# A change to a kernel

A Trainium2 kernel in Tile. Each change is traced through the code before it is run; then its result is given, and at the end why.

## The inputs

From the reference program:

~~~python
kernel_name = 'mk_gnn_ffn_d1_gnn_r8_1ae234'
~~~

The reference program's inputs, by name, type and shape:

~~~text
x: float32 [6250, 512]
src: int32 [100000]
dst: int32 [100000]
edge_attr_8: float32 [100000, 8]
L0_gnn_Wq: float32 [512, 512]
L0_gnn_bq: float32 [512]
L0_gnn_Wk: float32 [512, 512]
L0_gnn_bk: float32 [512]
L0_gnn_Wv: float32 [512, 512]
L0_gnn_bv: float32 [512]
L0_gnn_Wo: float32 [512, 512]
L0_gnn_bo: float32 [512]
L0_ffn_Wa: float32 [3, 160, 160]
L0_ffn_ba: float32 [3, 160]
L0_ffn_Ws: float32 [3, 160, 160]
L0_ffn_bs: float32 [3, 160]
~~~

## The kernel

This version passes the check below. Parts that the changes do not touch are left out, as marked.

~~~python
import math
from contextlib import ExitStack
import concourse.bass as bass
import concourse.tile as tile
from concourse import mybir
from concourse.ap import dram_disjoint_views
from concourse._compat import with_exitstack
F32 = mybir.dt.float32
I32 = mybir.dt.int32
AF = mybir.ActivationFunctionType
OP = mybir.AluOpType
AX = mybir.AxisListType
ET = mybir.EngineType
PSUM = bass.MemoryType.PSUM
DRAM = bass.MemoryType.DRAM
P = 128
# ... lines 17 to 19 left out
LOB = 17
OFF = 2048
LOM = (1 << LOB) - 1
ROW = 9
GB = 4
TK = 256
LA = 6
CAP = [34] + [25, 24, 23, 22, 21, 21, 20, 20, 20, 19, 19, 19] + [18] * 5 + [17] * 4 + [16] * 5 \
    + [15] * 5 + [14] * 4 + [13] * 4 + [12] * 3 + [11] * 3 + [10, 9, 8]
PART = 12
CG = 16
# ... lines 31 to 34 left out
):
    nc = tc.nc
    N, D = x.shape
    E = src.shape[0]
    H = edge_attr.shape[1]
    DK = D // H
    KC = D // P
    GE = Wa.shape[1]
    assert D == 512 and H == 8 and GE == 160
    NB = -(-N // P)
    NP = NB * P
    CE = -(-E // P)
    REM = E - (P - 1) * CE
    LO = 1024
# ... lines 49 to 52 left out
    LASTR = N - (NB - 1) * P
    const = ctx.enter_context(tc.tile_pool(name="const", bufs=1))
    dram = ctx.enter_context(tc.tile_pool(name="dram", bufs=1, space=DRAM))
    def ctile(shape, name, dt=F32, pool=const):
        return pool.tile(shape, dt, tag=name, name=name)
    iota_i = ctile([P, P], "iota_i", I32)
    nc.gpsimd.iota(iota_i, pattern=[[1, P]], base=0, channel_multiplier=0)
    part_i = ctile([P, 1], "part_i", I32)
    nc.gpsimd.iota(part_i, pattern=[[0, 1]], base=0, channel_multiplier=1)
    iota = ctile([P, P], "iota")
    nc.vector.tensor_copy(iota, iota_i)
    part = ctile([P, 1], "part")
    nc.vector.tensor_copy(part, part_i)
    ident = ctile([P, P], "ident")
    nc.vector.tensor_scalar(ident, iota, part, None, op0=OP.is_equal)
# ... lines 68 to 70 left out
    xx_d = ctile([NP, 2 * D], "xx_d", pool=dram)
# ... lines 72 to 77 left out
    nid = ctile([P, NB], "nid", I32)
# ... lines 79 to 81 left out
    def gather(dst_t, table, idx):
        nc.gpsimd.indirect_dma_start(
            out=dst_t, out_offset=None, in_=table,
            in_offset=bass.IndirectOffsetOnAxis(ap=idx, axis=0))
# ... lines 86 to 108 left out
    nc.gpsimd.iota(wgt_i, pattern=[[0, 4], [-1, 16]], base=16, channel_multiplier=0)
# ... lines 110 to 121 left out
    def sort_all(bufs, nh, nl, sgn, alt, psum, tick):
# ... lines 123 to 136 left out
        for d in range(1, nh.bit_length()):
            for j0 in range(0, nj, 4):
                j1 = min(j0 + 4, nj)
                pt = psum.tile([P, 4 * P], F32, tag="st", name="st")
# ... lines 141 to 153 left out
            for j0 in range(0, nj, 4):
                j1 = min(j0 + 4, nj)
                pt = psum.tile([P, 4 * P], F32, tag="st", name="st")
                for j in range(j0, j1):
                    nc.tensor.transpose(pt[:nh, (j - j0) * P:(j - j0 + 1) * P],
                                        hv[cur][:, j * nh:(j + 1) * nh], ident)
                nc.vector.tensor_copy(lv[1 - cur][:, j0 * P:j1 * P], pt[:nh, :(j1 - j0) * P])
# ... lines 161 to 165 left out
                tick()
        return lv[cur]
    with tc.tile_pool(name="sort", bufs=1, side="right") as sp, \
            tc.tile_pool(name="node", bufs=1, side="right") as wp, \
# ... lines 170 to 192 stand in the diff
        alt = ctile([P, 1], "alt", pool=sp)
        nc.vector.tensor_scalar(alt, alt_i, -2.0, 1.0, op0=OP.mult, op1=OP.add)
        gray = ctile([P, P], "gray", I32, pool=sp)
        nc.vector.tensor_scalar(gray, iota_i, 1, None, op0=OP.logical_shift_right)
        nc.vector.tensor_tensor(gray, gray, iota_i, op=OP.bitwise_xor)
        sgn = ctile([P, 7, P], "sgn", pool=sp)
        bit = ctile([P, 7, P], "bit", I32, pool=sp)
# ... lines 200 to 202 left out
        nc.vector.tensor_scalar(sgn, bit, -2.0, 1.0, op0=OP.mult, op1=OP.add)
        SG = 7
        NG = -(-NB // SG)
        xts = {}
        mean, rstd, shft = [ctile([P, NG * SG], nm, pool=wp) for nm in ("mean", "rstd", "shft")]
        if NB * P > N:
            nc.gpsimd.memset(rstd, 1.0)
            nc.gpsimd.memset(mean, 0.0)
        def nrows(b):
            return min(P, N - b * P)
        def load_x(b):
            xts[b] = np2.tile([P, D], F32, tag="xt", name="xt", bufs=3 * SG)
            nc.sync.dma_start(xts[b][:nrows(b)], x[b * P:b * P + nrows(b)])
        for b in range(SG):
            load_x(b)
# ... lines 218 to 234 stand in the diff
            g0, g1 = g * SG, min(g * SG + SG, NB)
            nc.scalar.activation(rstd[:, g0:g1], rstd[:, g0:g1], AF.Sqrt, bias=eps, scale=1.0 / D)
        def group_rstd(g):
            g0, g1 = g * SG, min(g * SG + SG, NB)
            nc.vector.reciprocal(rstd[:, g0:g1], rstd[:, g0:g1])
            nc.vector.tensor_tensor(shft[:, g0:g1], mean[:, g0:g1], rstd[:, g0:g1], op=OP.mult)
# ... lines 241 to 247 stand in the diff
        def turn(b, xn):
            r = nrows(b)
            pt = nps.tile([P, KC, P], F32, tag="tr", name="tr")
            for c in range(KC):
                nc.tensor.transpose(pt[:, c, :r], xn[:r, c * P:(c + 1) * P], ident[:r, :r])
            xnT = np2.tile([P, KC, P], F32, tag="xnT", name="xnT", bufs=3)
            nc.scalar.copy(xnT[:, :, :r], pt[:, :, :r])
            return xnT
        def node_work():
            xn, xnT = {}, {}
            group_rstd(0)
            for b in range(3):
                xn[b] = norm(b)
            xnT[0] = turn(0, xn.pop(0))
            yield
            seen = SG
            loaded = 2 * SG
            for b in range(NB):
                r = nrows(b)
# ... lines 267 to 273 stand in the diff
                        nc.tensor.matmul(pm[:r], xnT[b][:, c, :r], wkv[nm_][:, c, :],
                                         start=(c == 0), stop=(i == 1 and c == KC - 1))
                        if c < KC - 1 or i == 0:
                            yield
                    if i == 0:
                        nc.tensor.matmul(pm[:r], row1[:, :r], bkr, start=False, stop=True)
                        yield
                    nc.scalar.copy(kvt[:r, i * D:(i + 1) * D], pm[:r])
                nc.sync.dma_start(kv_d[b * P:b * P + r], kvt[:r])
                del xnT[b]
                if b + 3 < NB:
                    xn[b + 3] = norm(b + 3)
                for _ in range(3 if seen < b + 2 * SG else 1):
                    if seen < NB:
                        stats(seen)
                        if seen % SG == SG - 1 or seen == NB - 1:
                            group_sd(seen // SG)
# ... lines 291 to 293 left out
                            loaded += 1
                if b == 3:
                    group_rstd(1)
                elif (b + 6) % SG == 0 and 2 <= (b + 6) // SG < NG:
# ... lines 298 to 310 stand in the diff
                nc.gpsimd.memset(dt_, 0)
            nc.sync.dma_start(bt[:P - 1, :c1 - c0], full[:, c0:c1])
            nc.sync.dma_start(dt_[:P - 1, :c1 - c0], dfull[:, c0:c1])
            if last:
                r0 = (P - 1) * CE + c0
                nc.sync.dma_start(bt[P - 1:, :last], edge_attr[r0:r0 + last].rearrange(
                    "(p c) h -> p c h", p=1))
                nc.sync.dma_start(dt_[P - 1:, :last], dst[r0:r0 + last].rearrange(
# ... lines 319 to 325 stand in the diff
        def other_work():
            zr = ctile([P, 2 * D], "zr", pool=wp)
            nc.gpsimd.memset(zr, 0.0)
            if N < NP:
                nc.sync.dma_start(xx_d[N:], zr[:NP - N])
            nc.sync.dma_start(rec_d[0:1, :], zr[0:1, :ROW])
            yield
            chunks = list(range(0, CE, CB))
            cur = load_edges(chunks[0])
            for i in range(6):
# ... lines 336 to 354 stand in the diff
            nc.sync.dma_start(bvt, on_all(bv, 0, D))
            nc.sync.dma_start(bqr, bq.rearrange("(o n) -> o n", o=1))
            nc.sync.dma_start(bor, bo.rearrange("(o n) -> o n", o=1))
            wns = [load_step(s, w) for s, w in enumerate((Wa, Ws))]
            for s, (w, b_) in enumerate(((Wa, ba), (Ws, bs))):
                for p_ in range(2):
                    c = 2 * s + p_
                    cl = slice(c * R2, (c + 1) * R2)
                    with nc.allow_non_contiguous_dma(reason="a few columns of small matrices"):
                        for f0, col in ((0, 0), (2, 35)):
                            fr = slice(4 * p_ + f0, 4 * p_ + f0 + 2)
# ... lines 366 to 371 left out
                        nc.sync.dma_start(w2[cl, NC4, 2 * c:2 * c + 2], wc[P:])
                        for l, bt in ((0, b0), (1, b1)):
                            bc = b_[l].rearrange("(p n) -> p n", n=1)
                            nc.sync.dma_start(bt[:, c:c + 1], bc[:P])
# ... lines 376 to 382 stand in the diff
                for ic, (i0, ni) in enumerate(((0, P), (P, R2))):
                    nc.tensor.transpose(pt[ic][:ni, :P], wn[:, 0, i0:i0 + ni], ident)
                    nc.tensor.transpose(pt[ic][:ni, P:GE], wn[:R2, 1, i0:i0 + ni], ident[:R2, :R2])
                nc.scalar.copy(w1mm[s], pt[0][:, :P])
                for p_ in range(2):
                    c = 2 * s + p_
                    cl = slice(c * R2, (c + 1) * R2)
                    nc.scalar.copy(w1ml[c][:, cl], pt[0][:, P:GE])
                    nc.scalar.copy(w1lm[c][cl, :], pt[1][:R2, :P])
                    nc.scalar.copy(w1ll[cl, cl], pt[1][:R2, P:GE])
                yield
        for b in range(SG):
            stats(b)
        group_sd(0)
        nodes, others = node_work(), other_work()
        count = [0]
        def tick(units=1.2, other=True):
            count[0] += 1
            if count[0] > 12:
                a, b = int((count[0] - 1) * units), int(count[0] * units)
                for _ in range(b - a):
                    next(nodes, None)
            if other and count[0] % 3 == 0:
# ... lines 406 to 411 stand in the diff
        nc.vector.tensor_copy(F0, F0i)
        dg = ctile([P, P], "dg", pool=sp)
        nc.vector.tensor_scalar(dg, ident, F0, None, op0=OP.mult)
        ones = ctile([P, P], "ones", pool=sp)
        nc.gpsimd.memset(ones, 1.0)
        pF = sps.tile([P, 4 * P], F32, tag="st", name="pF")
        nc.tensor.matmul(pF[:, :P], ones, dg, start=True, stop=True)
        Fr = ctile([P, P], "Fr", pool=sp)
        nc.vector.tensor_copy(Fr, pF[:, :P])
        nn_i = ctile([P, NB], "nn_i", I32, pool=sp)
        nc.gpsimd.iota(nn_i, pattern=[[P, NB]], base=OFF, channel_multiplier=1)
        nn = ctile([P, NB], "nn", pool=sp)
        nc.vector.tensor_copy(nn, nn_i)
        skey = ctile([P, NB], "skey", I32, pool=sp)
        nc.vector.tensor_scalar(skey, nn_i, LOB, None, op0=OP.logical_shift_left)
# ... lines 427 to 433 stand in the diff
        nc.vector.tensor_scalar(rowf, rowf, -1.0, 0.0, op0=OP.add, op1=OP.max)
        row_i = ctile([P, NB], "row_i", I32, pool=sp)
        nc.vector.tensor_copy(row_i, rowf)
# ... lines 437 to 443 stand in the diff
            tick(1.3)
        Pn = ctile([P, 64], "Pn", pool=sp)
        nc.gpsimd.memset(Pn, float(E + NP))
        nc.vector.scalar_tensor_tensor(Pn[:, :NB], rowf, float(LO), cnt, op0=OP.mult, op1=OP.add)
        pP = sps.tile([P, 4 * P], F32, tag="st", name="pP")
        nc.tensor.transpose(pP[:64, :P], Pn, ident)
        nc.tensor.transpose(pP[:NB, P:P + 1], Pn[0:1, 1:NB + 1], ident[0:1, 0:1])
        PT = ctile([64, P + 1], "PT", pool=sp)
        nc.vector.tensor_copy(PT[:, :P], pP[:64, :P])
        nc.vector.tensor_copy(PT[:NB, P:], pP[:NB, P:P + 1])
        dgT = ctile([64, P], "dgT", pool=sp)
        nc.vector.tensor_tensor(dgT[:NB], PT[:NB, 1:], PT[:NB, :P], op=OP.subtract)
        nc.vector.tensor_scalar(dgT[:NB], dgT[:NB], -1.0, None, op0=OP.add)
        dgT_i = ctile([64, P], "dgT_i", I32, pool=sp)
        nc.vector.tensor_copy(dgT_i[:NB], dgT[:NB])
        nc.sync.dma_start(deg_d.rearrange("(b p) -> b p", p=P), dgT_i[:NB])
        k2 = [ctile([P, P], f"k2{i}", pool=sp) for i in range(2)]
        nc.vector.memset(k2[0], float(64 * (LOM + 1)))
        nc.vector.tensor_scalar(dgT[:NB], dgT[:NB], 63.0, -1.0, op0=OP.min, op1=OP.mult)
        nc.vector.tensor_scalar(dgT[:NB], dgT[:NB], 63.0, float(LOM + 1), op0=OP.add, op1=OP.mult)
        nc.vector.tensor_tensor(k2[0][:NB], dgT[:NB], PT[:NB, :P], op=OP.add)
        srt2 = sort_all(k2, 64, P, sgn, alt, sps, lambda: tick(0.3))
        pT = sps.tile([P, 4 * P], F32, tag="st", name="pT")
        nc.tensor.transpose(pT[:, :64], srt2, ident[:64, :64])
        pk_i = ctile([P, 64], "pk_i", I32, pool=sp)
# ... lines 469 to 471 left out
        cap = ctile([1, NB], "cap", pool=sp)
        for c in sorted(set(CAP)):
            bl = [b for b in range(NB) if CAP[b] == c]
            nc.gpsimd.memset(cap[:, bl[0]:bl[-1] + 1], float(c))
        dm_i = ctile([1, NB], "dm_i", I32, pool=sp)
        nc.vector.tensor_scalar(dm_i, pk_i[0:1, :NB], LOB, None, op0=OP.logical_shift_right)
        dm = ctile([1, NB], "dm", pool=sp)
        nc.vector.tensor_scalar(dm, dm_i, -1.0, 63.0, op0=OP.mult, op1=OP.add)
        ov = ctile([1, 1], "ov", pool=sp)
# ... lines 481 to 492 stand in the diff
        kgi = kg.bitcast(I32)
        fl = ap_.tile([P, first + C], I32, tag="fl" + t, name="fl", bufs=min(nbuf, 2))
        nc.vector.tensor_scalar(fl, kgi, LOB, None, op0=OP.logical_shift_right)
        if ids is not None:
            nc.vector.tensor_copy(f0, fl[:, 0:1])
            nc.vector.tensor_scalar(ids, fl[:, 0:1], float(-OFF), None, op0=OP.add)
        neg = ap_.tile([P, C], F32, tag="neg" + t, name="neg", bufs=nbuf)
        nc.vector.tensor_scalar(neg, fl[:, first:], f0, NEG, op0=OP.not_equal, op1=OP.mult)
        eid = ap_.tile([P, C], I32, tag="eid" + t, name="eid", bufs=nbuf)
        nc.vector.tensor_scalar(eid, kgi[:, first:], LOM, None, op0=OP.bitwise_and)
        return neg, eid
    def softmax(lg, rec, neg, m0, den0):
        n = lg.shape[1]
        nc.vector.scalar_tensor_tensor(lg, lg, SCALE, rec[:, :, 1:], op0=OP.mult, op1=OP.add)
        nc.vector.tensor_tensor(lg, lg, neg[:, :, None].to_broadcast([P, n, H]), op=OP.add)
        m = ap_.tile([P, H], F32, tag="m", name="m", bufs=3)
        nc.vector.tensor_reduce(m, lg.rearrange("p c h -> p h c"), AX.X, OP.max)
        if m0 is None:
# ... lines 511 to 513 left out
        nc.vector.tensor_tensor(lg, lg, m[:, None, :].to_broadcast([P, n, H]), op=OP.subtract)
        nc.scalar.activation(lg, lg, AF.Exp)
        den = ap_.tile([P, H], F32, tag="den", name="den", bufs=3)
        nc.vector.tensor_reduce(den, lg.rearrange("p c h -> p h c"), AX.X, OP.add)
        cor = None
        if m0 is not None:
            cor = ap_.tile([P, H], F32, tag="cor", name="cor")
            nc.vector.tensor_tensor(cor, m0, m, op=OP.subtract)
            nc.scalar.activation(cor, cor, AF.Exp)
            nc.vector.tensor_tensor(den0, den0, cor, op=OP.mult)
            nc.vector.tensor_tensor(den, den, den0, op=OP.add)
        return m, den, cor
    def heads(t):
        return t.rearrange("p (h d) -> p h d", h=H)
    def add_to(y, p_y, cor):
        nc.vector.tensor_tensor(y, y, cor[:, :, None].to_broadcast([P, H, DK]), op=OP.mult)
        nc.vector.tensor_tensor(y, y, heads(p_y), op=OP.add)
    def divide(y, sums, den):
        some = ap_.tile([P, 1], F32, tag="some", name="some")
        nc.vector.tensor_scalar(some, den[:, 0:1], 0.5, None, op0=OP.is_gt)
        nc.vector.tensor_scalar(den, den, 0.5, None, op0=OP.max)
        nc.vector.reciprocal(den, den)
        nc.vector.tensor_tensor(
            y, sums, den[:, :, None].to_broadcast([P, H, DK]), op=OP.mult)
        nc.vector.scalar_tensor_tensor(y, heads(bvt), some, y, op0=OP.mult, op1=OP.add)
    def scatter(dst_t, src_t, idx, rows):
# ... lines 540 to 558 stand in the diff
        nc.vector.tensor_reduce(
            dot[:, s:s + n, :], k.rearrange("p s (h d) -> p s h d", h=H), AX.X, OP.add)
    def weigh(kvt, n, p, s, on_act):
        v = kvt[:, :n, D:].rearrange("p s (h d) -> p s h d", h=H)
        if on_act:
            for i in range(n):
                for h in range(H):
                    nc.scalar.mul(v[:, i, h], v[:, i, h], p[:, s + i, h:h + 1])
# ... lines 567 to 590 stand in the diff
                                       op0=OP.mult, op1=OP.mult)
        s1 = o2.tile([P, GB], F32, tag="s1", name="s1", bufs=2)
        nc.vector.tensor_scalar(s1[:, :n], sd[:, :n], 1.0, None, op0=OP.add)
        xn = o2.tile([P, GB, P], F32, tag="xn", name="xn")
# ... lines 595 to 603 stand in the diff
            op0=OP.is_gt, op1=OP.mult)
        nm = o2.tile([P, GB, 4], F32, tag="nm", name="nm")
        nc.vector.tensor_reduce(
            nm[:, :n], sc[:, :n].rearrange("p j (q k) -> p j q k", q=4), AX.X, OP.max)
        nz = o2.tile([P, GB, 4], F32, tag="nz", name="nz")
        nc.vector.tensor_scalar(nz[:, :n], nm[:, :n], 0.0, None, op0=OP.is_gt)
        nc.vector.tensor_scalar(nm[:, :n], nm[:, :n], -1.0, 16.0, op0=OP.mult, op1=OP.add)
        ft = o2.tile([P, GB, 2, 4], F32, tag="ft", name="ft")
        nc.vector.tensor_tensor(
            ft[:, :n, :, 0:2], nm[:, :n].rearrange("p j (f a) -> p j a f", f=2),
# ... lines 614 to 626 stand in the diff
            h1 = o2.tile([P, NC4 + 1, TK], F32, tag="h1", name="h1")
            for c in range(NC4 + 1):
                pm = ops.tile([P, D], F32, tag="mm", name="pm3")
                nc.tensor.matmul(pm[:, :nt], w0[:, c * P:(c + 1) * P], fT[:, t0:t1],
# ... lines 631 to 636 stand in the diff
                    terms = [(w1mm[c // 2], c), (w1lm[c], NC4)]
                else:
                    terms = [(w1ml[k], k) for k in range(NC4)] + [(w1ll, NC4)]
                pm = ops.tile([P, D], F32, tag="mm", name="pm4")
                for i, (w, k) in enumerate(terms):
                    nc.tensor.matmul(pm[:, :nt], w, h1[:, k, :nt],
# ... lines 643 to 657 stand in the diff
        nc.vector.tensor_tensor(
            md[:, :n], fl[:, :n, 1:3], fl[:, :n, 0:1].to_broadcast([P, n, 2]), op=OP.mult)
        na = o2.tile([P, GB], F32, tag="na", name="na")
        nc.vector.tensor_scalar(na[:, :n], fl[:, :n, 1], -1.0, 1.0, op0=OP.mult, op1=OP.add)
        nc.vector.tensor_tensor(md[:, :n, 1], md[:, :n, 1], na[:, :n], op=OP.mult)
        ac = o2.tile([P, GB], F32, tag="ac", name="ac")
        nc.vector.tensor_tensor(ac[:, :n], md[:, :n, 0], md[:, :n, 1], op=OP.add)
        ys = o2.tile([P, GB, 2, 4], F32, tag="ys", name="ys")
        nc.vector.tensor_tensor(
            ys[:, :n].rearrange("p j s k -> p j (s k)"),
            py[:, :n].rearrange("p j s k -> p j (s k)"),
            b2.rearrange("p c k -> p (c k)")[:, None, :].to_broadcast([P, n, 8]), op=OP.add)
        nc.vector.tensor_tensor(
            ys[:, :n], ys[:, :n], md[:, :n, :, None].to_broadcast([P, n, 2, 4]), op=OP.mult)
        yr = o2.tile([P, GB, 2, 2], F32, tag="yr", name="yr")
        nc.vector.tensor_tensor(
            yr[:, :n].rearrange("p j a k -> p j (a k)"), ys[:, :n, 0], ys[:, :n, 1], op=OP.add)
        de = o2.tile([P, GB, 33], F32, tag="de", name="de")
        nc.vector.scalar_tensor_tensor(
            de[:, :n, 32], yr[:, :n, 1, 1], 0.5, ac[:, :n], op0=OP.is_gt, op1=OP.mult)
        dg = o2.tile([P, GB, 2], F32, tag="dg", name="dg")
        nc.vector.tensor_scalar(
            dg[:, :n], yr[:, :n, :, 0], 0.0, 15.0, op0=OP.max, op1=OP.min)
        nc.vector.tensor_scalar(dg[:, :n], dg[:, :n], 8388608.0, None, op0=OP.add)
        nc.vector.tensor_scalar(dg[:, :n], dg[:, :n], -8388608.0, None, op0=OP.add)
        d16 = de[:, :n, :32].rearrange("p j (a k) -> p j a k", a=2)
        nc.vector.tensor_tensor(
            d16, iota[:, None, None, :16].to_broadcast([P, n, 2, 16]),
            dg[:, :n, :, None].to_broadcast([P, n, 2, 16]), op=OP.is_equal)
        nc.vector.scalar_tensor_tensor(
            de[:, :n, :32], de[:, :n, :32], 2.0, ac[:, :n, None].to_broadcast([P, n, 32]),
            op0=OP.mult, op1=OP.mult)
        nc.vector.tensor_tensor(
            x1[:, :n, 128:161], x1[:, :n, 128:161], de[:, :n], op=OP.add)
    views = dram_disjoint_views(out, NB)
    st = {}
    def fetch_keys(b):
        C = CAP[b]
# ... lines 696 to 739 stand in the diff
                dot = ap_.tile([P, n_, H], F32, tag="dot", name="dot", bufs=2)
                kvs = []
                for s in range(s0, s1, 2):
                    n = min(2, s1 - s)
                    kvt = kvp.tile([P, 2, 2 * D], F32, tag="kv", name="kv")
                    for k in range(n):
                        gather(kvt[:, k, :], kv_d, rec[:, s + k, 0:1].bitcast(I32))
# ... lines 747 to 787 stand in the diff
    def general(b, rows):
        pc = o2.tile([P, 1], I32, tag="g_pc", name="pc")
        with nc.allow_non_contiguous_dma(reason="a column of a small table"):
            nc.sync.dma_start(pc, pos_d.rearrange("(b p) -> p b", p=P)[:, b])
        k0 = o2.tile([P, 1], F32, tag="g_k0", name="k0")
        gather(k0, words, pc)
        f_i = o2.tile([P, 1], I32, tag="g_f", name="f_i")
        nc.vector.tensor_scalar(f_i, k0.bitcast(I32), LOB, None, op0=OP.logical_shift_right)
        f0 = o2.tile([P, 1], F32, tag="g_f0", name="f0")
        nc.vector.tensor_copy(f0, f_i)
        ids = o2.tile([P, 1], I32, tag="g_id", name="ids")
        nc.vector.tensor_scalar(ids, f_i, float(-OFF), None, op0=OP.add)
        dg_i = o2.tile([P, 1], I32, tag="g_dg", name="dg_i")
        gather(dg_i, deg_d.rearrange("(m n) -> m n", n=1), ids)
        dg_f = o2.tile([P, 1], F32, tag="g_df", name="dg_f")
        nc.vector.tensor_copy(dg_f, dg_i)
        pt = ops.tile([P, D], F32, tag="tr", name="ptg")
        nc.tensor.transpose(pt[0:1, :P], dg_f, ident)
        nr = o2.tile([1, 1], F32, tag="g_nr", name="nr")
        nc.vector.tensor_reduce(nr, pt[0:1, :P], AX.X, OP.max)
# ... lines 808 to 816 stand in the diff
        nc.vector.memset(m, FLOOR)
        den = o2.tile([P, H], F32, tag="g_d", name="den")
        nc.vector.memset(den, 0.0)
        rounds = nc.values_load(
            nr_i[0:1, 0:1], min_val=1, max_val=-(-E // CG),
            skip_runtime_bounds_check_because="no node has more edges than there are")
        with tc.For_i(0, rounds, 1):
            nc.vector.tensor_scalar(pc, pc, 1.0, float(NK - CG), op0=OP.add, op1=OP.min)
            kg = ap_.tile([P, CG], F32, tag="kg", name="kgg", bufs=2)
            gather(kg, words, pc)
            nc.vector.tensor_scalar(pc, pc, float(CG - 1), None, op0=OP.add)
            neg, eid = decode(kg, 0, CG, f0, "", LA + 2)
            rec = ap_.tile([P, CG, ROW], F32, tag="rec", name="recg", bufs=LA + 2)
            for s in range(CG):
                gather(rec[:, s, :], rec_d, eid[:, s:s + 1])
            dot = ap_.tile([P, CG, H], F32, tag="dot", name="dotg", bufs=2)
            kvs = []
            for s in range(0, CG, 2):
                kvt = kvp.tile([P, 2, 2 * D], F32, tag="kv", name="kvg")
                for i in range(2):
                    gather(kvt[:, i, :], kv_d, rec[:, s + i, 0:1].bitcast(I32))
                kvs.append((kvt, 2, s))
                dots(kvt, 2, q, dot, s)
            mx, dx, cor = softmax(dot, rec, neg, m, den)
            nc.vector.tensor_copy(m, mx)
            nc.vector.tensor_copy(den, dx)
            p_y = ops.tile([P, D], F32, tag="p_y", name="p_yg")
            for kvt, n, s in kvs:
                weigh(kvt, n, dot, s, False)
                for j in range(n):
                    nc.tensor.matmul(p_y, ident, kvt[:, j, D:], start=(s + j == 0),
                                     stop=(s + j == CG - 1))
# ... lines 849 to 857 stand in the diff
        general(slice(NB - 1, NB), LASTR)
_INS = ['x', 'src', 'dst', 'edge_attr_8', 'L0_gnn_Wq', 'L0_gnn_bq', 'L0_gnn_Wk', 'L0_gnn_bk', 'L0_gnn_Wv',
        'L0_gnn_bv', 'L0_gnn_Wo', 'L0_gnn_bo', 'L0_ffn_Wa', 'L0_ffn_ba', 'L0_ffn_Ws', 'L0_ffn_bs']
def kernel(**inputs):
# ... lines 862 to 868 left out
    for name in _INS:
        a = _np.ascontiguousarray(inputs[name])
        arrays[f"in_{name}_dram"] = a
        args.append(nc.dram_tensor(f"in_{name}_dram", a.shape, _mybir.dt.from_np(a.dtype), kind="ExternalInput").ap())
    shape = inputs["x"].shape
    args.append(nc.dram_tensor("out_0_dram", shape, _mybir.dt.float32, kind="ExternalOutput").ap())
# ... lines 875 to 878 left out
~~~

## The check

Each version is built for the chip and then run in the instruction-level simulator with its race detector on. The run must end, and the outputs must be finite and agree with the reference within bounds. A version can fail by a data race, a semaphore race, a deadlock, NaN or inf, wrong values, a read of memory that it has not written, or a refusal by the build. The simulator fills memory that was never written with NaN and refuses most reads of bytes that still belong to an earlier tile. Tile gives a tile its slot at its first write; tiles of one tag take their slots in the order in which the code first writes them, while other ready work may be reordered; a deadlock over slots is found when the kernel is built.

## Change 1, to the kernel above

~~~diff
--- before.py
+++ after.py
@@ -170,23 +170,29 @@
             tc.tile_pool(name="node2", bufs=2, side="right") as np2, \
             tc.tile_pool(name="sps", bufs=2, space=PSUM) as sps, \
             tc.tile_pool(name="nps", bufs=2, space=PSUM) as nps, \
-            tc.manual_schedule(engines={ET.PE, ET.Activation, ET.DVE, ET.Pool}):
+            ExitStack() as ctx2, \
+            tc.manual_schedule(engines={ET.PE, ET.Activation, ET.DVE, ET.Pool, ET.SP}):
         key = [ctile([P, LO], f"key{i}", pool=sp) for i in range(2)]
         ki = key[0].bitcast(I32)
         src_i = ctile([P, LO], "src_i", I32, pool=sp)
         nc.sync.dma_start(src_i[:P - 1, :CE], src[:(P - 1) * CE].rearrange("(p c) -> p c", c=CE))
-        nc.sync.dma_start(src_i[P - 1:, :REM], src[(P - 1) * CE:].rearrange("(p c) -> p c", p=1))
-        if REM < CE:
-            pad = ctile([1, CE - REM], "pad", I32, pool=sp)
-            nc.gpsimd.memset(pad, NP)
-            nc.scalar.dma_start(src_i[P - 1:, REM:CE], pad)
+        nc.sync.dma_start(src_i[P - 1:, :CE], src[E - CE:].rearrange("(p c) -> p c", p=1))
         nc.gpsimd.iota(src_i[:, CE:CE + NB], pattern=[[P, NB]], base=0, channel_multiplier=1)
         nc.gpsimd.memset(src_i[:, CE + NB:], NP)
         num_i = ctile([P, CE], "num_i", I32, pool=sp)
         nc.gpsimd.iota(num_i, pattern=[[1, CE]], base=1, channel_multiplier=CE)
-        nc.vector.tensor_scalar(src_i, src_i, float(OFF), None, op0=OP.add)
-        nc.vector.tensor_scalar(ki[:, CE:], src_i[:, CE:], LOB, None, op0=OP.logical_shift_left)
-        nc.vector.tensor_scalar(ki[:, :CE], src_i[:, :CE], LOB, None, op0=OP.logical_shift_left)
+        col_i = ctile([P, CE], "col_i", I32, pool=sp)
+        nc.gpsimd.iota(col_i, pattern=[[1, CE]], base=0, channel_multiplier=0)
+        twice = ctile([P, 1], "twice", pool=sp)
+        nc.vector.tensor_scalar(twice, part, float(P - 1), float(CE - REM), op0=OP.is_equal,
+                                op1=OP.mult)
+        nc.vector.tensor_scalar(num_i, num_i, twice, None, op0=OP.subtract)
+        nc.vector.tensor_scalar(col_i, col_i, twice, float(NP + OFF), op0=OP.is_lt, op1=OP.mult)
+        nc.vector.tensor_scalar(ki[:, CE:], src_i[:, CE:], float(OFF), None, op0=OP.add)
+        nc.vector.tensor_scalar(ki[:, CE:], ki[:, CE:], LOB, None, op0=OP.logical_shift_left)
+        nc.vector.scalar_tensor_tensor(ki[:, :CE], src_i[:, :CE], float(OFF), col_i,
+                                       op0=OP.add, op1=OP.max)
+        nc.vector.tensor_scalar(ki[:, :CE], ki[:, :CE], LOB, None, op0=OP.logical_shift_left)
         nc.vector.tensor_tensor(ki[:, :CE], ki[:, :CE], num_i, op=OP.bitwise_or)
         alt_i = ctile([P, 1], "alt_i", I32, pool=sp)
         nc.vector.tensor_scalar(alt_i, part_i, 1, None, op0=OP.bitwise_and)
@@ -218,17 +224,17 @@
         wkv = {}
         for nm, w in (("k", Wk), ("v", Wv)):
             wkv[nm] = ctile([P, KC, D], "w" + nm, pool=wp)
-            nc.scalar.dma_start(wkv[nm], w.rearrange("(c p) n -> p c n", p=P))
+            nc.sync.dma_start(wkv[nm], w.rearrange("(c p) n -> p c n", p=P))
         bkr = ctile([1, D], "bkr", pool=wp)
-        nc.scalar.dma_start(bkr, bk.rearrange("(o n) -> o n", o=1))
+        nc.sync.dma_start(bkr, bk.rearrange("(o n) -> o n", o=1))
         for b in range(SG, 2 * SG):
             load_x(b)
         def stats(b):
             r = nrows(b)
-            jk = np2.tile([P, D], F32, tag="jk", name="jk", bufs=2)
+            jk = np2.tile([P, D], F32, tag="jk", name="jk", bufs=1)
             nc.scalar.activation(jk[:r], xts[b][:r], AF.Copy, scale=-1.0 / D,
                                  accum_out=mean[:r, b:b + 1])
-            jk = np2.tile([P, D], F32, tag="jk", name="jk", bufs=2)
+            jk = np2.tile([P, D], F32, tag="jk", name="jk", bufs=1)
             nc.scalar.activation(jk[:r], xts[b][:r], AF.Square, bias=mean[:r, b:b + 1], scale=1.0,
                                  accum_out=rstd[:r, b:b + 1])
         def group_sd(g):
@@ -241,7 +247,9 @@
         def norm(b):
             r = nrows(b)
             xn = np2.tile([P, D], F32, tag="xn", name="xn", bufs=4)
-            nc.scalar.activation(xn[:r], xts.pop(b)[:r], AF.Identity, bias=shft[:r, b:b + 1],
+            xt = xts.pop(b)
+            nc.sync.dma_start(xx_d[b * P:b * P + r, :D], xt[:r])
+            nc.scalar.activation(xn[:r], xt[:r], AF.Identity, bias=shft[:r, b:b + 1],
                                  scale=rstd[:r, b:b + 1])
             nc.sync.dma_start(xx_d[b * P:b * P + r, D:], xn[:r])
             return xn
@@ -267,7 +275,7 @@
                 if b + 1 < NB:
                     xnT[b + 1] = turn(b + 1, xn.pop(b + 1))
                     yield
-                kvt = np2.tile([P, 2 * D], F32, tag="kvt", name="kvt", bufs=4)
+                kvt = np2.tile([P, 2 * D], F32, tag="kvt", name="kvt", bufs=3)
                 for i, nm_ in enumerate("kv"):
                     pm = nps.tile([P, D], F32, tag="mm", name="pm", bufs=4)
                     for c in range(KC):
@@ -298,13 +306,15 @@
                     group_rstd((b + 6) // SG)
                 yield
         CB = 196
+        eg_cm = tc.tile_pool(name="edge", bufs=2, side="right")
+        eg = eg_cm.__enter__()
         full = edge_attr[:(P - 1) * CE].rearrange("(p c) h -> p c h", c=CE)
         rec_v = rec_d[1:].rearrange("(p c) k -> p c k", p=P)
         dfull = dst[:(P - 1) * CE].rearrange("(p c) -> p c", c=CE)
         def load_edges(c0):
             c1 = min(c0 + CB, CE)
-            bt = np2.tile([P, CB, H], F32, tag="bt", name="bt")
-            dt_ = np2.tile([P, CB], I32, tag="dt", name="dt")
+            bt = eg.tile([P, CB, H], F32, tag="bt", name="bt")
+            dt_ = eg.tile([P, CB], I32, tag="dt", name="dt")
             last = max(min(c1, REM) - c0, 0)
             if last < c1 - c0:
                 nc.gpsimd.memset(bt, 0.0)
@@ -319,7 +329,7 @@
                     "(p c) -> p c", p=1))
             return bt, dt_, c0, c1
         def load_step(s, w):
-            wn = np2.tile([P, 2, GE], F32, tag="wn", name="wn")
+            wn = eg.tile([P, 2, GE], F32, tag="wn", name="wn")
             nc.sync.dma_start(wn[:, 0, :], w[1, :P, :])
             nc.sync.dma_start(wn[:R2, 1, :], w[1, P:, :])
             return wn
@@ -336,19 +346,14 @@
                 yield
             for i in range(len(chunks)):
                 nxt = load_edges(chunks[i + 1]) if i + 1 < len(chunks) else None
-                for _ in range(4):
+                for _ in range(6):
                     yield
                 bt, dt_, c0, c1 = cur
-                R = np2.tile([P, CB, ROW], F32, tag="R", name="R", bufs=1)
+                R = eg.tile([P, CB, ROW], F32, tag="R", name="R")
                 nc.scalar.copy(R[:, :c1 - c0, 1:], bt[:, :c1 - c0])
                 nc.gpsimd.tensor_copy(R.bitcast(I32)[:, :c1 - c0, 0], dt_[:, :c1 - c0])
                 nc.sync.dma_start(rec_v[:, c0:c1], R[:, :c1 - c0])
                 cur = nxt
-                yield
-            for r0 in range(0, N, 8 * P):
-                r1 = min(r0 + 8 * P, N)
-                nc.sync.dma_start(xx_d[r0:r1, :D], x[r0:r1])
-                yield
                 yield
             nc.sync.dma_start(wq, Wq.rearrange("(c p) n -> p c n", p=P))
             nc.sync.dma_start(wo, Wo.rearrange("(c p) n -> p c n", p=P))
@@ -376,7 +381,7 @@
                             nc.sync.dma_start(bt[cl, NC4:], bc[P:])
                         nc.sync.dma_start(b2[:, c, :], on_all(b_, 2 * GE + 100, 2))
                     yield
-            for _ in range(4):
+            for _ in range(6):
                 yield
             for s, wn in enumerate(wns):
                 pt = [nps.tile([P, D], F32, tag="tr", name="ptw") for _ in range(2)]
@@ -406,6 +411,10 @@
                 next(others, None)
         srt = sort_all(key, P, LO, sgn, alt, sps, tick)
         nc.sync.dma_start(sorted_d.rearrange("(p c) -> p c", c=LO), srt)
+        for _ in others:
+            pass
+        eg_cm.__exit__(None, None, None)
+        gp = ctx2.enter_context(tc.tile_pool(name="gr", bufs=7, side="right"))
         F0i = ctile([P, 1], "F0i", I32, pool=sp)
         nc.vector.tensor_scalar(F0i, srt.bitcast(I32)[:, 0:1], LOB, None, op0=OP.logical_shift_right)
         F0 = ctile([P, 1], "F0", pool=sp)
@@ -427,7 +436,7 @@
         rowf = ctile([P, NB], "rowf", pool=sp)
         for c0 in range(0, NB, SG):
             n = min(SG, NB - c0)
-            cmp = np2.tile([P, SG, P], F32, tag="gr", name="cmp", bufs=5)
+            cmp = gp.tile([P, SG, P], F32, tag="gr", name="cmp")
             nc.vector.tensor_tensor(cmp[:, :n], Fr[:, None, :].to_broadcast([P, n, P]),
                                     nn[:, c0:c0 + n, None].to_broadcast([P, n, P]), op=OP.is_lt)
             nc.vector.tensor_reduce(rowf[:, c0:c0 + n], cmp[:, :n], AX.X, OP.add)
@@ -437,7 +446,7 @@
         cnt = ctile([P, NB], "cnt", pool=sp)
         srows = sorted_d.rearrange("(p c) -> p c", c=LO)
         for b in range(NB):
-            gr = np2.tile([P, LO], F32, tag="gr", name="gr", bufs=5)
+            gr = gp.tile([P, LO], F32, tag="gr", name="gr")
             gather(gr, srows, row_i[:, b:b + 1])
             nc.vector.tensor_scalar(gr, gr, skey.bitcast(F32)[:, b:b + 1], None, op0=OP.is_lt,
                                     op1=OP.add, accum_out=cnt[:, b:b + 1])
@@ -481,12 +490,11 @@
         nc.vector.tensor_tensor(dm, dm, cap, op=OP.is_gt)
         nc.vector.tensor_reduce(ov, dm, AX.X, OP.max)
         nc.vector.tensor_copy(over_i, ov)
-        for it in (nodes, others):
-            for _ in it:
-                pass
+        for _ in nodes:
+            pass
     main = dict(reuse_waits="tile")
     ap_ = ctx.enter_context(tc.tile_pool(name="ap", bufs=2, **main))
-    kvp = ctx.enter_context(tc.tile_pool(name="kvp", bufs=12, **main))
+    kvp = ctx.enter_context(tc.tile_pool(name="kvp", bufs=11, **main))
     o2 = ctx.enter_context(tc.tile_pool(name="o2", bufs=1, **main))
     ops = ctx.enter_context(tc.tile_pool(name="ops", bufs=2, space=PSUM, **main))
     def decode(kg, first, C, f0, t, nbuf, ids=None):
@@ -540,19 +548,18 @@
         nc.gpsimd.indirect_dma_start(
             out=dst_t, out_offset=bass.IndirectOffsetOnAxis(ap=idx[:rows], axis=0),
             in_=src_t[:rows], in_offset=None)
-    def project(xg):
+    def project(xg, q):
         pt = ops.tile([P, KC, P], F32, tag="tr", name="tr")
         for c in range(KC):
             nc.tensor.transpose(pt[:, c, :], xg[:, D + c * P:D + (c + 1) * P], ident)
         xT = o2.tile([P, KC, P], F32, tag="xT", name="xT", bufs=2)
         nc.scalar.copy(xT, pt)
+        yield
         pm = ops.tile([P, D], F32, tag="mm", name="pmq")
         for c in range(KC):
             nc.tensor.matmul(pm, xT[:, c, :], wq[:, c, :], start=(c == 0), stop=False)
         nc.tensor.matmul(pm, row1, bqr, start=False, stop=True)
-        q = o2.tile([P, D], F32, tag="q", name="q", bufs=2)
         nc.scalar.copy(q, pm)
-        return q
     def dots(kvt, n, q, dot, s):
         k = kvt[:, :n, :D]
         nc.vector.tensor_tensor(k, k, q[:, None, :].to_broadcast([P, n, D]), op=OP.mult)
@@ -567,24 +574,28 @@
         else:
             nc.vector.tensor_tensor(
                 v, v, p[:, s:s + n, :, None].to_broadcast([P, n, H, DK]), op=OP.mult)
-    def attend_out(y, x1, mv):
+    def attend_out(y, xg, x1, mv):
         pt = ops.tile([P, KC, P], F32, tag="tr", name="tr")
         yf = y.rearrange("p h d -> p (h d)")
         for c in range(KC):
             nc.tensor.transpose(pt[:, c, :], yf[:, c * P:(c + 1) * P], ident)
         yT = o2.tile([P, KC, P], F32, tag="xT", name="yT", bufs=2)
         nc.scalar.copy(yT, pt)
+        yield
         pm = ops.tile([P, D], F32, tag="mm", name="pm2")
         for c in range(KC):
             nc.tensor.matmul(pm, yT[:, c, :], wo[:, c, :], start=(c == 0), stop=False)
         nc.tensor.matmul(pm, row1, bor, start=False, stop=True)
-        nc.vector.tensor_tensor(x1, pm, x1, op=OP.add)
+        yield
+        yield
+        nc.vector.tensor_tensor(x1, pm, xg[:, :D], op=OP.add)
         st = o2.tile([P, 6], F32, tag="st", name="st", bufs=2)
         nc.vector.bn_stats(st, x1)
         nc.vector.bn_aggr(mv, st)
     def alu(x1, mv, n):
         sd = o2.tile([P, GB], F32, tag="sd", name="sd", bufs=2)
         nc.scalar.activation(sd[:, :n], mv[:, :n, 1], AF.Sqrt, bias=eps, scale=1.0)
+        yield
         nc.vector.reciprocal(sd[:, :n], sd[:, :n])
         nb_ = o2.tile([P, GB], F32, tag="nb", name="nb", bufs=2)
         nc.vector.scalar_tensor_tensor(nb_[:, :n], mv[:, :n, 0], -1.0, sd[:, :n],
@@ -595,9 +606,10 @@
         for j in range(n):
             nc.vector.tensor_scalar(
                 xn[:, j], x1[:, j, :P], mv[:, j, 0:1], sd[:, j:j + 1], op0=OP.subtract, op1=OP.mult)
-            nc.scalar.activation(x1[:, j, :D], x1[:, j, :D], AF.Identity, bias=nb_[:, j:j + 1],
+            nc.scalar.activation(x1[:, j], x1[:, j], AF.Identity, bias=nb_[:, j:j + 1],
                                  scale=s1[:, j:j + 1])
         ntok = n * P
+        yield
         sc = o2.tile([P, GB, 4 * 16], F32, tag="sc", name="sc")
         nc.vector.scalar_tensor_tensor(
             sc[:, :n], xn[:, :n, 16:80], 0.5, wgt[:, None, :].to_broadcast([P, n, 64]),
@@ -614,13 +626,16 @@
             nz[:, :n].rearrange("p j (f a) -> p j a f", f=2), op=OP.mult)
         nc.vector.tensor_copy(
             ft[:, :n, :, 2:4], xn[:, :n, None, 105:107].to_broadcast([P, n, 2, 2]))
+        yield
         pf = ops.tile([P, D], F32, tag="tr", name="pf")
         for j in range(n):
             nc.tensor.transpose(
                 pf[:8, j * P:(j + 1) * P], ft[:, j].rearrange("p a f -> p (a f)"), ident)
+        yield
         fT = o2.tile([8, GB * P], F32, tag="fT", name="fT")
         nc.vector.tensor_copy(fT[:, :ntok], pf[:8, :ntok])
         yf = o2.tile([8, GB * P], F32, tag="yf", name="yf")
+        yield
         for t0 in range(0, ntok, TK):
             t1 = min(t0 + TK, ntok)
             nt = t1 - t0
@@ -631,6 +646,7 @@
                                  start=True, stop=True)
                 nc.scalar.activation(h1[:, c, :nt], pm[:, :nt], AF.Relu,
                                      bias=b0[:, c:c + 1], scale=1.0)
+            yield
             h2 = o2.tile([P, NC4 + 1, TK], F32, tag="h2", name="h2")
             for c in range(NC4 + 1):
                 if c < NC4:
@@ -643,15 +659,20 @@
                                      start=(i == 0), stop=(i == len(terms) - 1))
                 nc.scalar.activation(h2[:, c, :nt], pm[:, :nt], AF.Relu,
                                      bias=b1[:, c:c + 1], scale=1.0)
+                if c % 2:
+                    yield
+            yield
             p3 = ops.tile([8, D], F32, tag="p3", name="p3", bufs=1)
             for c in range(NC4 + 1):
                 nc.tensor.matmul(p3[:, :nt], w2[:, c, :], h2[:, c, :nt],
                                  start=(c == 0), stop=(c == NC4))
+            yield
             nc.vector.tensor_copy(yf[:, t0:t1], p3[:, :nt])
         py = ops.tile([P, GB, 2, 4], F32, tag="py", name="py", bufs=1)
         for j in range(n):
             nc.tensor.transpose(py[:, j].rearrange("p s k -> p (s k)"),
                                 yf[:, j * P:(j + 1) * P], ident[:8, :8])
+        yield
         fl = o2.tile([P, GB, 3], F32, tag="fl2", name="fl")
         nc.vector.tensor_scalar(fl[:, :n], xn[:, :n, 0:3], 0.5, None, op0=OP.is_gt)
         md = o2.tile([P, GB, 2], F32, tag="md", name="md")
@@ -696,44 +717,91 @@
         t, nbuf = ("0", 1) if b == 0 else ("", LA + 2)
         kg = ap_.tile([P, C + 1], F32, tag="kg" + t, name="kg", bufs=min(nbuf, 2))
         gather(kg, words, pos_i[:, b:b + 1])
+        st[b] = dict(kg=kg)
+    def read_keys(b):
+        C = CAP[b]
+        t, nbuf = ("0", 1) if b == 0 else ("", LA + 2)
         f0 = ap_.tile([P, 1], F32, tag="f0", name="f0")
-        neg, eid = decode(kg, 1, C, f0, t, nbuf, ids=nid[:, b:b + 1])
+        neg, eid = decode(st[b]["kg"], 1, C, f0, t, nbuf, ids=nid[:, b:b + 1])
         rec = ap_.tile([P, C, ROW], F32, tag="rec" + t, name="rec", bufs=nbuf)
-        st[b] = dict(neg=neg, rec=rec, eid=eid, left=list(range(C)))
+        st[b].update(neg=neg, rec=rec, eid=eid, left=list(range(C)))
     def fetch_rec(b, n):
         s_ = st[b]
         for s in s_["left"][:n]:
             gather(s_["rec"][:, s, :], rec_d, s_["eid"][:, s:s + 1])
         s_["left"] = s_["left"][n:]
+    ends = {}
+    def fetch_nodes(b):
+        if b - 4 in ends:
+            run(ends.pop(b - 4))
+        xg = ap_.tile([P, 2 * D], F32, tag="xg", name="xg", bufs=4)
+        gather(xg, xx_d, nid[:, b:b + 1])
+        st[b].update(xg=xg, q=o2.tile([P, D], F32, tag="q", name="q", bufs=3))
+    going = []
     groups = {}
-    def fetch_nodes(b):
+    def pump():
+        for g in list(going):
+            if next(g, True):
+                going.remove(g)
+    def run(g):
+        for _ in g:
+            pass
+        if g in going:
+            going.remove(g)
+    def group_end(g, n):
+        x1, mv, _ = groups[g]
+        for _ in alu(x1, mv, n):
+            yield
+        yield
+        yield
+        for j in range(n):
+            scatter(views[g + j], x1[:, j], nid[:, g + j:g + j + 1],
+                    LASTR if g + j == NB - 1 else P)
+    def start_group(g):
+        if g - 2 * GB in groups:
+            run(groups.pop(g - 2 * GB)[2])
+        groups[g] = [o2.tile([P, GB, D], F32, tag="x1", name="x1", bufs=2),
+                     o2.tile([P, GB, 2], F32, tag="mv", name="mv", bufs=2), None]
+    def part_end(b, i, parts, p_y, cor, den):
+        for _ in range(3):
+            yield
+        s_ = st[b]
+        if i:
+            y = s_["y"]
+            add_to(y, p_y, cor)
+        else:
+            y = s_["y"] = o2.tile([P, H, DK], F32, tag="y", name="y", bufs=2)
+            if parts > 1:
+                nc.vector.tensor_copy(y, heads(p_y))
+        if i < parts - 1:
+            return
+        divide(y, y if i else heads(p_y), den)
+        yield
         g = b - b % GB
-        if g not in groups:
-            groups[g] = (o2.tile([P, GB, 2 * D], F32, tag="x1", name="x1", bufs=2),
-                         o2.tile([P, GB, 2], F32, tag="mv", name="mv", bufs=2))
-        gather(groups[g][0][:, b - g], xx_d, nid[:, b:b + 1])
-    later = []
-    with tc.manual_schedule(engines={ET.Pool}):
+        if g == b:
+            start_group(g)
+        x1, mv, _ = groups[g]
+        for _ in attend_out(y, s_["xg"], x1[:, b - g], mv[:, b - g]):
+            yield
+        del st[b]
+        if b - g == GB - 1 or b == NB - 1:
+            groups[g][2] = group_end(g, b - g + 1)
+            going.append(groups[g][2])
+    with tc.manual_schedule(engines={ET.PE, ET.Activation, ET.DVE, ET.Pool}):
         for b in range(LA + 1):
             fetch_keys(b)
+            read_keys(b)
             if b:
                 fetch_rec(b - 1, P)
-        for b in range(2):
-            fetch_nodes(b)
+        fetch_nodes(0)
+        run(project(st[0]["xg"], st[0]["q"]))
         for b in range(NB):
             C = CAP[b]
             s_ = st[b]
-            rec = s_["rec"]
-            x1, mv = groups[b - b % GB]
-            j0 = b % GB
-            if b + LA + 1 < NB:
-                fetch_keys(b + LA + 1)
+            rec, q = s_["rec"], s_["q"]
             ahead = b + LA if b + LA < NB else None
-            while later and later[0][0] <= b:
-                later.pop(0)[1]()
-            q = project(x1[:, j0])
             parts = -(-C // PART)
-            m = den = y = None
+            m = den = None
             for i in range(parts):
                 s0, s1 = C * i // parts, C * (i + 1) // parts
                 n_ = s1 - s0
@@ -747,41 +815,33 @@
                     kvs.append((kvt, n, s - s0))
                     if ahead is not None:
                         fetch_rec(ahead, 2)
+                    if s == s0 and i == 0:
+                        if b + LA + 1 < NB:
+                            fetch_keys(b + LA + 1)
+                        if b + 1 < NB:
+                            fetch_nodes(b + 1)
+                    pump()
+                    if s == s0 and i == parts - 1 and b + 1 < NB:
+                        pj = project(st[b + 1]["xg"], st[b + 1]["q"])
+                        going.append(pj)
                     dots(kvt, n, q, dot, s - s0)
-                if i == parts - 1:
-                    if ahead is not None:
-                        fetch_rec(ahead, P)
-                    if b + 2 < NB:
-                        fetch_nodes(b + 2)
+                    if s == s0 + 2 and i == parts - 1 and b + LA + 1 < NB:
+                        read_keys(b + LA + 1)
+                if i == parts - 1 and ahead is not None:
+                    fetch_rec(ahead, P)
                 m, den, cor = softmax(dot, rec[:, s0:s1], s_["neg"][:, s0:s1], m, den)
                 p_y = ops.tile([P, D], F32, tag="p_y", name="p_y")
                 for k, (kvt, n, s) in enumerate(kvs):
-                    weigh(kvt, n, dot, s, (k * 3) % 5 >= 2)
+                    weigh(kvt, n, dot, s, k % 2 == 1)
                     for j in range(n):
                         nc.tensor.matmul(p_y, ident, kvt[:, j, D:], start=(s + j == 0),
                                          stop=(s + j == n_ - 1))
-                if i:
-                    add_to(y, p_y, cor)
-                    if i == parts - 1:
-                        divide(y, y, den)
-                else:
-                    y = o2.tile([P, H, DK], F32, tag="y", name="y", bufs=2)
-                    if parts == 1:
-                        divide(y, heads(p_y), den)
-                    else:
-                        nc.scalar.copy(y, heads(p_y))
-            attend_out(y, x1[:, j0, :D], mv[:, j0])
-            if j0 == GB - 1 or b == NB - 1:
-                alu(x1, mv, j0 + 1)
-                def store(x1=x1, b=b, j0=j0):
-                    for j in range(j0 + 1):
-                        blk = b - j0 + j
-                        scatter(views[blk], x1[:, j, :D], nid[:, blk:blk + 1],
-                                LASTR if blk == NB - 1 else P)
-                later.append((b + 3, store))
-            del st[b]
-        for _, f in later:
-            f()
+                ends[b] = part_end(b, i, parts, p_y, cor, den)
+                going.append(ends[b])
+            if b + 1 < NB:
+                run(pj)
+        while going:
+            pump()
     with nc.allow_non_contiguous_dma(reason="columns of a small table"):
         over = nc.values_load(over_i[0:1, 0:1], min_val=0, max_val=1,
                               skip_runtime_bounds_check_because="it is the result of a comparison")
@@ -808,9 +868,10 @@
         nr_i = o2.tile([1, 1], I32, tag="g_ni", name="nr_i")
         nc.vector.tensor_scalar(nr_i, nr, 1.0, float(CG - 1), op0=OP.max, op1=OP.add)
         nc.vector.tensor_scalar(nr_i, nr_i, CG.bit_length() - 1, None, op0=OP.logical_shift_right)
-        x1 = o2.tile([P, GB, 2 * D], F32, tag="x1", name="x1", bufs=2)
-        gather(x1[:, 0], xx_d, ids)
-        q = project(x1[:, 0])
+        xg = ap_.tile([P, 2 * D], F32, tag="xg", name="xgg", bufs=4)
+        gather(xg, xx_d, ids)
+        q = o2.tile([P, D], F32, tag="q", name="qg", bufs=3)
+        run(project(xg, q))
         y = o2.tile([P, H, DK], F32, tag="y", name="y", bufs=2)
         nc.vector.memset(y, 0.0)
         m = o2.tile([P, H], F32, tag="g_m", name="m")
@@ -849,9 +910,10 @@
             add_to(y, p_y, cor)
         divide(y, y, den)
         mv = o2.tile([P, GB, 2], F32, tag="mv", name="mv", bufs=2)
-        attend_out(y, x1[:, 0, :D], mv[:, 0])
-        alu(x1, mv, 1)
-        scatter(out, x1[:, 0, :D], ids, rows)
+        x1 = o2.tile([P, GB, D], F32, tag="x1", name="x1", bufs=2)
+        run(attend_out(y, xg, x1[:, 0], mv[:, 0]))
+        run(alu(x1, mv, 1))
+        scatter(out, x1[:, 0], ids, rows)
     with tc.If(over > 0):
         with tc.For_i(0, NB - 1, 1) as b:
             general(bass.ds(b, 1), P)
~~~

### Trace

1. Hunks in order.
 - Setup: SP joins the manual schedule. The last `src_i` row is read from `src[E - CE:]`. New tiles `col_i` and `twice`; keys are formed without changing `src_i`.
 - Weight loads move to SP; `jk` goes to 1 slot, `kvt` to 3.
 - `norm` stores `xt` into `xx_d[:, :D]`, and the DRAM-to-DRAM copy goes away.
 - Pool `edge` takes `bt`, `dt`, `wn`, `R`. It closes after the sort, and pool `gr` (7 slots) opens.
 - `kvp` goes 12 to 11. `xg` gets 4 slots, `q` 3, and `x1` is halved.
 - `project`, `attend_out` and `alu` become generators. `pump`, `run`, `part_end` and `group_end` interleave them. The main schedule now fixes PE, Activation, DVE and Pool.
 - `general` is adapted to the new signatures.

2. Keys. On partition 127, `twice` = CE − REM and column c holds edge E − CE + c. `num_i` there is 1 + 127·CE + c − (CE − REM) = E − CE + c + 1, the edge number plus one. Columns below `twice` get `max(src + OFF, NP + OFF)` = NP + OFF, the padding key. Other columns take max with 0. All values are far below 2^24, so VectorE's fp32 arithmetic, as the Trainium skill's VectorE page gives it, is exact. The shifts stand in separate instructions. Closed.

3. NB. `bl[0]` must exist for every value in `CAP`, and 8 stands only at the last index. The list length is 1+12+5+4+5+5+4+4+3+3+3 = 49. `CAP[b]` also bounds NB from above. So NB = 49, and the last four-block groups start at 44 (blocks 44 to 47) and 48 (one block).

4. Phase one on SP. Does an in-order SP wait on something issued later? `load_x` for 14 blocks precedes the stats. `norm(b)` emits its `xt` store, the Activation, then the `xn` store, each after its producer. `bt` and `dt` hold chunk i and i+1 in two slots, and chunk i−1's readers are already emitted. `jk` with one slot has only Activation writers in sequence. `kvt` is stored in its own trip. Two `wn` fit two slots. Closed.

5. `xx_d`. Rows below N get :D from `xt[:r]` and D: from `xn[:r]`; rows from N come from `zr`. `for _ in nodes: pass` finishes before the main phase. Closed by that loop.

6. Space. `edge` is 2·(6272+784+1280+7056) = 30784 bytes and `gr` is 7·4096 = 28672, at different times. The old code held 23728 + 20480 together. The main phase changes by +16384 (`xg`), −16384 (`x1`), +2048 (`q`), −8192 (`kvp`). It shrinks. PSUM tags keep their 8 banks.

7. Generator timing. `part_end` yields on pumps 1 to 3; on pump 4 it reads `p_y`. For the last part, pump 5 runs the first stage of `attend_out`, pump 6 the matmuls, pump 7 idles, and pump 8 adds into `x1`, deletes `st[b]` and, at a group's end, appends `group_end`.

8. `p_y`, two slots. With C = 13 the parts are 6 and 7 columns, giving 3 and 4 pumps. The previous block's `p_y` is read on the first pump of part 1, before that part's own `p_y` matmul. The next use follows the same pattern. Closed.

9. `mm`, two slots. Could the held `pm2` block `alu`? `pm2` is held from pump 6 to pump 8. Blocks last at least 4 pumps, so only one is held at a time; `pm3` and `pm4` are read in the same step and can cycle through the other slot. Closed if slots come from a free pool, which is how Tile allocates them.

10. `pump` mutates `going` while stepping a copy. `start_group` may run an older `group_end`, but that generator stands earlier in the list, so `going.remove` is not reached twice. Closed.

11. `alu` with single-slot tags. `o2` has `bufs=1`, and `xn = o2.tile([P, GB, P], F32, tag="xn", name="xn")` gives no override. Counting the yields for n = 4: sd 1, xn 2, ft 3, pf 4, fT 5, then five per TK trip (h1, c=1, c=3, end of h2, p3). Two trips bring it to 15, and py makes 16. `xn` is first written on step 2 and last read on step 17, by `nc.vector.tensor_scalar(fl[:, :n], xn[:, :n, 0:3], 0.5, ...)`. So two `alu` runs must start at least 16 pumps apart. Does every pair?

12. Middle trip: blocks 44 to 47 have caps 11, 11, 10, 9, hence 6+6+5+5 = 22 pumps. The `alu` of group 40 is well past step 17 before that of group 44 begins. Closed for that pair.

13. Last trip: block 48 has cap 8, one part, 4 pumps (s = 0, 2, 4, 6). `part_end(47)` takes its pumps 1 to 4 there. Its pump 8 is drain pump 4 in `while going: pump()`, and appends `group_end(44)`. `part_end(48)` is appended after the fourth pump, so its pump 8 is drain pump 8, and appends `group_end(48)` because `b == NB - 1`.

14. Drain. `alu(44)` takes step 1 on drain pump 5 and step 2 (`xn`) on pump 6; its step 17 is pump 21. `alu(48)` takes step 1 on pump 9 and step 2 on pump 10, where `nc.vector.tensor_scalar(xn[:, j], ...)` is its first write of tag `xn`. On pump 10 `alu(44)` is only at step 6, the first `h1`.

15. Is there a guard? `start_group(48)` runs only `groups.pop(g - 2 * GB)`, which is group 40. `fetch_nodes(48)` ran `ends` of block 44, not a group end. The main loop finishes nothing of group 44. Nothing orders `alu(44)` before `alu(48)`.

16. Consequence. DVE is in `manual_schedule`, so it keeps code order. The `xn` write of group 48 needs the only slot, which frees after group 44's read of `xn` for `fl`. That read stands later on the same DVE stream. The write waits on a release behind it, with no engine outside the cycle able to break it. `sd` and `nb_` have two slots, so they do not stop it sooner. `sc`, `nm` and `ft` of group 48 come after `xn`. `x1` and `mv` have two slots and group 40's are done.

17. Remaining places. `read_keys` runs at `s == s0 + 2` of the last part; every part has at least 4 columns, so it runs. `rec` has 8 slots for b to b+7. `q` is written at the latest by `run(pj)`, before block b+1 uses it. `general` uses `run` sequentially, so its tiles do not overlap.

18. The forecast is a slot deadlock on tag `xn`, between the last full group and the lone block 48. It follows from the emission order and does not depend on timing, so it should appear at build, ahead of any value check. No other fault was found to be met first. The remaining doubt is whether the manual schedule keeps DVE in strict code order.

Verdict before the run: it deadlocks (chance of passing: 7 in 100).

### Result

The version deadlocked.

~~~text
DeadlockException: Deadlock detected!
Tile xn_19066 (needed by I-19067, InstTensorScalarPtr from kernel.py::607) is waiting for a slot of tag 'xn' (without tag= or offset=, a tile's tag is its name) of pool 'o2' (bufs=1); all of that tag's slots are held by xn_19012.
Tile pm4_19088 (needed by I-19089, InstMatmult from kernel.py::658) is waiting for a slot of tag 'mm' of pool 'ops' (bufs=2); all of that tag's slots are held by pm4_19070, pm4_19074.
If the tiles on a line above must be live at the same time, raise bufs= for their tag or give some of them another tag.
  line 937, in kernel: with _tile.TileContext(nc) as tc:
~~~

## Trying a fix

Step 16 found it: `xn_19066` is group 48's write, `xn_19012` group 44's tile in the single slot. The `pm4_19088` line follows: Activation waits behind group 48's blocked `xn` reads of `x1`. Repair: group 44's `alu` must be emitted whole before group 48's starts.

~~~diff
--- before.py
+++ after.py
@@ -786,4 +786,6 @@
         del st[b]
         if b - g == GB - 1 or b == NB - 1:
+            if g:
+                run(groups[g - GB][2])
             groups[g][2] = group_end(g, b - g + 1)
             going.append(groups[g][2])
~~~

`run` finishes group 44's `alu` and scatters before group 48's generator exists, so every single-slot tag is free in code order. `pm2` of block 48 has been read by then, and group 44 stands earlier in `going`, so its removal is safe. Earlier groups are at least 22 pumps apart and already finished; for them the call does nothing. No space is added. A race or wrong value that the build failure hid is the remaining risk. Chance of passing: 85 in 100.

The patched version was refused by the build.

~~~text
ValueError: list.remove(x): x not in list
  line 940, in kernel: gnn_ffn_kernel(tc, *args)
  line 846, in gnn_ffn_kernel: pump()
  line 745, in pump: going.remove(g)
~~~

### A second try, on top of the first

The first cause holds and no slot line is left, but the patch fell short: its list order was misjudged. Line 846 is the `pump()` of the drain, line 745 the `going.remove(g)` inside `pump`. `part_end(48)` is appended before the drain, and `part_end(47)` appends `group_end(44)` only on drain pump 4, so `part_end(48)` stands earlier in `going`. On drain pump 8 the added `run` exhausts `group_end(44)` and removes it from `going`. The copy made by `list(going)` still holds it. `pump` reaches it, `next(g, True)` gives True, and the second removal raises ValueError. `pump` has to pass over a generator that left `going` during the same round. A membership test there covers this call and also the `run` in `start_group`.

~~~diff
--- before.py
+++ after.py
@@ -742,5 +742,5 @@
     def pump():
         for g in list(going):
-            if next(g, True):
+            if g in going and next(g, True):
                 going.remove(g)
     def run(g):
~~~

The test skips only generators already finished by `run`; all others step as before, so the emitted instruction order is unchanged. `alu(44)` has taken three steps when `run` emits the rest, ahead of group 48's first step, so tag `xn` is free in code order. No tile is added. Since this refusal came while code was still being emitted, scheduling, races and values of the patched version are unseen, and they carry the remaining risk. Chance of passing: 84 in 100.

The patched version passed the check.

The pass confirms that group 44's steps emitted ahead of group 48's first clear both slot waits, and that the membership test ends the ValueError; the patched version was not run on a chip. It cures the fault. It gives up the interleaving of those two groups' steps in the drain. The first forecast's "group 44 stands earlier in `going`" is false: `part_end(48)` does, as the second try found. Every other single-slot tag of `alu` is covered by the same call.

## Why change 1 failed

The rule is that a tile whose tag has one slot waits for the last use of the earlier tile. Where both stand on one engine held in code order, as here on DVE, that last use must be emitted before the next tile's first write. The first message and the code's order bear this out. Before the change `alu` ran as one plain call, so the `alu` emissions of two groups never interleaved.

The second fault is one of Python lists. `pump` walks a copy of `going`, so a generator that `run` finishes and removes during a round is still met later in that round. A test of membership before the removal is enough to prevent the error. Before the first try, `start_group` was the one place where `run` was called inside a round, and the group end that it names is already past its last step.

On a chip. The build stops while the instructions are being ordered, so no program exists and nothing reaches a chip.

The trace in hindsight. Right cause and right tag. Steps 13 to 16 decided it: drain pumps 6, 10 and 21 recount correctly, as do the 16 yields for four blocks and the cap list of 49.

Step 11 is false in "must start at least 16 pumps apart". The older generator is stepped first within a pump, so group 48's step 2 may share a pump with group 44's step 17; 15 apart suffices. The actual gap is 4, so the finding stands.

Step 10 looked at the `run` in `start_group` alone. Its reason, the older generator standing earlier in the list, does not carry over to a `run` of group 44 from `part_end(48)`.

The trace did not foresee the blocked `mm` slots. Both are held by pm4 tiles, not by the `pm2` weighed in step 9. Step 18's doubt, whether DVE keeps code order, is settled by the message. Step 9 rested on slots coming from a free pool, which is how Tile allocates them; the patched version's pass agrees with it.

To carry over. When a plain call becomes a generator stepped beside others on engines held in code order, count for each single-slot tag the steps from the step of the later run's first write to the step of the earlier run's last use and compare with the smallest gap between two starts, including the short last group and the final drain. For a tag with more slots, of which each run takes one, compare with the gap to the start that comes as many runs later as the tag has slots. When one generator may finish another, check also that the loop stepping a copy of the list passes over those already removed.
